# A change to a kernel

A Trainium2 kernel in Tile for eight cores. Each change is traced through the code before it is run; then its result is given, and at the end why.

## The inputs

From the reference program:

~~~python
kernel_name = 'mk_macaron_d1_jaxref_r8_ae27de'
~~~

The reference program's inputs, by name, type and shape, before any split over the cores:

~~~text
L0_attn_hidden_states: bfloat16 [4, 256, 512]
L0_attn_Wqkv: bfloat16 [512, 544]
L0_attn_Wo: bfloat16 [512, 512]
L0_ffn_router_w: bfloat16 [512, 16]
L0_ffn_router_b: bfloat16 [16]
L0_ffn_router_bias: bfloat16 [16]
L0_ffn_ew1: bfloat16 [16, 512, 128]
L0_ffn_eb1: bfloat16 [16, 128]
L0_ffn_ew2: bfloat16 [16, 512, 128]
L0_ffn_eb2: bfloat16 [16, 128]
L0_ffn_ew3: bfloat16 [16, 128, 512]
L0_ffn_eb3: bfloat16 [16, 512]
L0_ffn_sw1: bfloat16 [512, 256]
L0_ffn_sb1: bfloat16 [256]
L0_ffn_sw2: bfloat16 [512, 256]
L0_ffn_sb2: bfloat16 [256]
L0_ffn_sw3: bfloat16 [256, 512]
L0_ffn_sb3: bfloat16 [512]
~~~

## The kernel

This version passes the check below. Lines that stand in the diff are not repeated here, as marked.

~~~python
import numpy as np
import concourse.bass as bass
from concourse import mybir
from concourse.libnrt import PhysicalAddress, logical_to_physical_core_id
from concourse.kernels.custom_comms.operand import get_peer_info
BF = mybir.dt.bfloat16
F32 = mybir.dt.float32
I32 = mybir.dt.int32
ACT = mybir.ActivationFunctionType
# ... lines 10 to 51 stand in the diff
def kernel(tc, ins, outs):
# ... lines 53 to 80 stand in the diff
        nc.scalar.dma_start(out=rbias[:], in_=i["router_bias"].unsqueeze(0).to_broadcast([128, 16]))
        brow = cst.tile([36, 128], BF, name="brow")
        nc.scalar.dma_start(out=brow[0:16, :], in_=i["eb1"][:])
# ... lines 84 to 89 stand in the diff
        nc.sync.dma_start(out=sw2[:], in_=i["sw2"].rearrange("(p c) n -> p c n", c=4))
        sw3 = cst.tile([128, 2, 512], BF, name="sw3")
        nc.sync.dma_start(out=sw3[:], in_=i["sw3"].rearrange("(c p) n -> p c n", c=2))
        b3 = cst.tile([17, 512], BF, name="b3")
        nc.sync.dma_start(out=b3[0:16, :], in_=i["eb3"][:])
        nc.sync.dma_start(out=b3[16:17, :], in_=i["sb3"].unsqueeze(0))
# ... lines 96 to 111 stand in the diff
        def load_slot(s, e):
            d = bass.ds(e, 1)
            nc.sync.dma_start(out=s1[s][:].unsqueeze(1), in_=i["ew1"][d].rearrange("e (p c) n -> p e c n", c=4))
            nc.sync.dma_start(out=s2[s][:].unsqueeze(1), in_=i["ew2"][d].rearrange("e (p c) n -> p e c n", c=4))
            nc.sync.dma_start(out=s3[s][:].unsqueeze(1), in_=i["ew3"][d].rearrange("e p n -> p e n"))
        ones_r = cst.tile([1, 128], BF, name="ones_r")
# ... lines 118 to 123 stand in the diff
        nc.scalar.activation(warm[:], mhalf[0:1, :], ACT.Exp)
        wqe = cst.tile([128, 4, 8, 4, 32], BF, name="wqe")
        wke = cst.tile([128, 4, 4, 32], BF, name="wke")
        nc.vector.memset(wqe[:], 0.0)
        nc.vector.memset(wke[:], 0.0)
        def expand_weights():
# ... lines 130 to 142 stand in the diff
            bp = ps_a.tile([128, 36], BF, name="bp", tag="a")
# ... lines 144 to 150 stand in the diff
            nc.vector.bn_aggr(out=mv[:], in_=st[:])
            rstd = wk.tile([128, 1], F32, name="rstd")
            ve = wk.tile([128, 1], F32, name="ve")
            nc.vector.tensor_scalar(ve[:], mv[:, 1:2], 1e-5, None, ALU.add)
            nc.gpsimd.tensor_tensor(rstd[:], ve[:], mhalf[:], ALU.pow)
            xn = wk.tile([128, 512], BF, name="xn")
            nc.vector.tensor_scalar(xn[:], xt, mv[:, 0:1], rstd[:], ALU.subtract, ALU.mult)
            tp = ps_a.tile([128, 4, 128], BF, name="tp", tag="a")
# ... lines 159 to 177 stand in the diff
                hmm(hp, lambda c: sw1[:, c, 128 * sh:128 * sh + 128], lambda c: sw2[:, c, 128 * sh:128 * sh + 128])
                shp.append(hp)
            nmax = wk.tile([128, 1], F32, name="nmax")
            nc.vector.tensor_reduce(nmax[:], lg[:], AX.X, ALU.max, negate=True)
            ex = wk.tile([128, 16], F32, name="ex")
            sm = wk.tile([128, 1], F32, name="sm")
            nc.scalar.activation(ex[:], lg[:], ACT.Exp, bias=nmax[:], scale=1.0, accum_out=sm[:])
            rs = wk.tile([128, 1], F32, name="rs")
            nc.vector.reciprocal(rs[:], sm[:])
            sc = wk.tile([128, 16], F32, name="sc")
            nc.vector.scalar_tensor_tensor(sc[:], ex[:], rs[:], rbias[:], ALU.mult, ALU.add)
            gm = wk.tile([128, 8], F32, name="gm")
            nc.gpsimd.memset(gm[:, 4:8], -1e30)
            nc.vector.tensor_reduce(gm[:, 0:4], sc[:].rearrange("t (g e) -> t g e", g=4), AX.X, ALU.max)
            g8 = wk.tile([128, 8], F32, name="g8")
            nc.vector.max(g8[:], gm[:])
            pen = wk.tile([128, 4], F32, name="pen")
            nc.vector.tensor_scalar(pen[:], gm[:, 0:4], g8[:, 1:2], -1e30, ALU.is_lt, ALU.mult)
            ms = wk.tile([128, 16], F32, name="ms")
            nc.vector.tensor_tensor(
                ms[:].rearrange("t (g e) -> t g e", g=4),
                sc[:].rearrange("t (g e) -> t g e", g=4),
                pen[:].unsqueeze(2).to_broadcast([128, 4, 4]),
                ALU.add,
            )
            m8 = wk.tile([128, 8], F32, name="m8")
# ... lines 204 to 210 stand in the diff
            k8 = wk.tile([1, 8], F32, name="k8")
            nc.vector.max(k8[:], key[:])
            a8 = wk.tile([1, 8], F32, name="a8")
            nc.vector.tensor_scalar(a8[:], k8[:], 16.0, -16.0, ALU.is_ge, ALU.mult)
            ei = wk.tile([1, 12], I32, name="ei")
            nc.vector.tensor_tensor(ei[:, 0:6], a8[:, 0:6], k8[:, 0:6], ALU.add)
            nc.vector.tensor_copy(ei[:, 6:8], k8[:, 4:8:2])
            eng = [ENG.Activation, ENG.PE, ENG.DVE, ENG.SP, ENG.Pool]
            why = "values are built in 0..31 by the kernel from clamped counts"
            _, ev = nc.values_load_multi_w_load_instructions(ei[0:1, 0:8], engines=eng, min_val=0, max_val=31, skip_runtime_bounds_check_because=why)
            E = [nc.s_assert_within(v, 0, 15, skip_runtime_bounds_check_because=why) for v in ev[0:6]]
            if not resident:
                for s in range(6):
                    load_slot(s, E[s])
            gate = wk.tile([128, 17], BF, name="gate")
            nc.gpsimd.memset(gate[:, 16:17], 1.0)
            nc.vector.scalar_tensor_tensor(gate[:, 0:16], ms[:], m8[:, 1:2], sc[:], ALU.is_ge, ALU.mult)
            def act(hp, b1, b1h, b2, g, w3t, start):
                s = wk.tile([128, 128], F32, name="s", bufs=3)
                nc.scalar.activation(s[:], hp[:, 0:128], ACT.Tanh, bias=b1h, scale=0.5)
                u = wk.tile([128, 128], F32, name="u", bufs=3)
                h = wk.tile([128, 128], BF, name="h", bufs=3)
                if g is not None:
                    nc.vector.scalar_tensor_tensor(u[:], s[:], 1.0, g, ALU.add, ALU.mult)
                else:
                    nc.vector.tensor_scalar(u[:], s[:], 1.0, None, ALU.add)
                nc.vector.scalar_tensor_tensor(u[:], hp[:, 128:256], b2, u[:], ALU.add, ALU.mult)
                nc.vector.scalar_tensor_tensor(h[:], hp[:, 0:128], b1, u[:], ALU.add, ALU.mult)
                nc.tensor.matmul(y, h[:], w3t, start=start, stop=False)
            for sh in range(2):
                act(shp[sh], bT[:, 16 + sh:17 + sh], bTh[:, 16 + sh:17 + sh], bT[:, 34 + sh:35 + sh], None, sw3[:, sh, :], sh == 0)
            def expert(s, e):
                d = bass.ds(e, 1)
                hp = ps_a.tile([128, 384], F32, name="hp", tag="a")
                if resident:
                    hmm(hp, lambda c: w1[:, d, c, :].squeeze(1), lambda c: w2[:, d, c, :].squeeze(1))
                else:
                    hmm(hp, lambda c: s1[s][:, c, :], lambda c: s2[s][:, c, :])
                nc.tensor.matmul(hp[:, 256:384], gate[:, d].to_broadcast([128, 128]), ident, start=True, stop=True)
                act(hp, bT[:, d], bTh[:, d], bT[:, bass.ds(e + 18, 1)], hp[:, 256:384],
                    w3[:, d, :].squeeze(1) if resident else s3[s][:], False)
            for s in range(4):
                expert(s, E[s])
            with tc.If(ev[6] >= 16):
                kk = wk.tile([1, 16], F32, name="kk")
                nc.vector.match_replace(kk[:], k8[:], key[:], -1.0)
                k8b = wk.tile([1, 8], F32, name="k8b")
                nc.vector.max(k8b[:], kk[:])
                nc.vector.tensor_tensor(ei[:, 8:10], a8[:, 6:8], k8[:, 6:8], ALU.add)
                nc.vector.tensor_copy(ei[:, 10:11], k8b[:, 0:1])
                _, ev2 = nc.values_load_multi_w_load_instructions(ei[0:1, 8:11], engines=eng, min_val=0, max_val=31, skip_runtime_bounds_check_because=why)
                E2 = [nc.s_assert_within(v, 0, 15, skip_runtime_bounds_check_because=why) for v in ev2[0:2]]
                if not resident:
                    for s in range(2):
                        load_slot(6 + s, E2[s])
                for s in range(4, 6):
                    expert(s, E[s])
                with tc.If(ev[7] >= 16):
                    for s in range(2):
                        expert(6 + s, E2[s])
                    with tc.If(ev2[2] >= 16):
                        a8b = wk.tile([1, 8], F32, name="a8b")
                        nc.vector.tensor_scalar(a8b[:], k8b[:], 16.0, -16.0, ALU.is_ge, ALU.mult)
                        eib = wk.tile([1, 8], I32, name="eib")
                        nc.vector.tensor_tensor(eib[:], a8b[:], k8b[:], ALU.add)
                        with tc.For_i(0, 8, 1) as it:
                            _, (e,) = nc.values_load_multi_w_load_instructions(eib[0:1, bass.ds(it, 1)], engines=eng, min_val=0, max_val=15, skip_runtime_bounds_check_because=why)
# ... lines 278 to 384 stand in the diff
                if me != 0:
                    pa = PhysicalAddress.from_phys(logical_to_physical_core_id(base, arm.node_id_4), node_id=arm.node_id_4)
                    pi = get_peer_info(arm.pa, pa)
                    cc.remote_dma(every[:, me, :], yo[:], remote_sem=s_y, **_peer(pi))
                else:
                    n = 0
                    for m in range(1, 8):
# ... lines 392 to 398 stand in the diff
~~~

## The check

Each version is built for the chip and then run in the instruction-level simulator with its race detector on. The run must end, and the outputs must be finite and agree with the reference within bounds. A version can fail by a data race, a semaphore race, a deadlock, NaN or inf, wrong values, a read of memory that it has not written, or a refusal by the build. The simulator fills memory that was never written with NaN and refuses most reads of bytes that still belong to an earlier tile. Tile gives a tile its slot at its first write; tiles of one tag take their slots in the order in which the code first writes them, while other ready work may be reordered; a deadlock over slots is found when the kernel is built.

## Change 1, to the kernel above

~~~diff
--- before.py
+++ after.py
@@ -10,42 +10,58 @@
 ALU = mybir.AluOpType
 AX = mybir.AxisListType
 ENG = mybir.EngineType
-NEG = -30000.0
-RES = False
+NEG = -1.0e30
+BIG = 3.0e38
+QMAX = 3.3
+KMAX = 0.57
+OKMIN = 128
 def input_shard_spec():
-    return {"L0_attn_hidden_states": (("core_a", "core_b"), "hbm", None)}
+    return {"L0_attn_hidden_states": (("core_a", "core_b"), None, None)}
 def _bf(a):
     import ml_dtypes
     return np.asarray(a, dtype=np.float32).astype(ml_dtypes.bfloat16)
 def _consts():
     slopes = (2.0 ** -0.25) ** np.arange(1, 33, dtype=np.float64)
+    n = np.arange(128)
     qc = np.zeros((2, 8, 128), np.float32)
-    kown = np.zeros((2, 128), np.float32)
-    ksend = np.zeros((2, 2, 128), np.float32)
+    kc = np.zeros((2, 2, 128), np.float32)
     for g in range(4):
         b = 32 * g
         for c in range(8):
-            s = np.float32(slopes[g * 8 + c])
+            s = np.float32(slopes[c * 4 + g])
             hi = np.float32(_bf(s)); mid = np.float32(_bf(s - hi)); lo = np.float32(_bf(s - hi - mid))
             qc[0, c, b + 16], qc[0, c, b + 17], qc[0, c, b + 18] = hi, mid, lo
             qc[1, c, b + 19] = -hi
-            qc[0, c, b + 20] = 1.0
-        kown[0, b + 16:b + 19] = 1.0
-        kown[1, b + 19] = 1.0
-        for par in range(2):
-            ksend[par, 0, b + 16:b + 19] = 1.0
-            ksend[par, 1, b + 16:b + 19] = -128.0
-            ksend[par, 1, b + 19] = 1.0
-            ksend[par, 1, b + 20] = NEG if par == 1 else 0.0
-    rows = np.stack([np.arange(128), np.ones(128)]).astype(np.float32)
-    qrows = np.stack([np.ones(128), np.arange(128)]).astype(np.float32)
-    small = np.concatenate([qc.reshape(2, 1024), kown, rows, qrows], axis=1)
+        for r in range(2):
+            kc[r, 0, b + 16:b + 19] = 1.0
+            kc[r, 1, b + 16:b + 19] = r
+            kc[r, 1, b + 19] = 1.0
+    krows = np.stack([2 * n, np.ones(128)]).astype(np.float32)
+    small = np.zeros((8, 896), np.float32)
+    for c4 in range(4):
+        for q in range(2):
+            small[2 * c4 + q, 0:128] = qc[q, c4]
+            small[2 * c4 + q, 128:256] = qc[q, 4 + c4]
+            small[2 * c4 + q, 256 + 128 * c4:384 + 128 * c4] = (np.ones(128), n + np.where(n < 64, 63, 127))[q]
+    small[0:2, 768:896] = krows
     ident = np.eye(128, dtype=np.float32)
-    j = np.arange(128)
-    mask = np.where(j[:, None] <= j[None, :], 0.0, NEG).astype(np.float32)
-    big = np.concatenate([ident, mask], axis=1)
-    iota16 = np.tile(np.arange(16, dtype=np.float32)[None], (1, 1))
-    return _bf(small), _bf(ksend.reshape(4, 128)), _bf(big), iota16
+    clip = np.zeros((2, 128, 2, 64), np.float32)
+    add = np.full((2, 128, 4, 64), NEG, np.float32)
+    j = np.arange(64)
+    for r in range(2):
+        own = j[:, None] <= j[None, :]
+        oth = (j[:, None] <= j[None, :]) if r == 1 else (j[:, None] < j[None, :])
+        clip[r, :, 0] = np.concatenate([own, oth]) * BIG
+        clip[r, :, 1] = np.concatenate([oth, own]) * BIG
+        for col, (first, isown) in enumerate(((0, 1), (0, 0), (64, 0), (64, 1))):
+            kp = 2 * (first + j) + (r if isown else 1 - r)
+            add[r, :, col, :] = np.where(kp[None, :] <= 2 * n[:, None] + r, 0.0, NEG)
+    iota16 = np.arange(16, dtype=np.float32)[None]
+    lim = np.full((128, 4), 1000.0, np.float32)
+    lim[n % 32 < 16] = [QMAX, -QMAX, KMAX, -KMAX]
+    lim[:, 1::2] = -lim[:, 0::2]
+    return (_bf(small), _bf(kc.reshape(4, 128)), _bf(ident), _bf(clip.reshape(256, 128)),
+            _bf(add.reshape(256, 256)), iota16, lim)
 def _peer(pi):
     pid, rid, mask = (getattr(pi, f) for f in ("peer_pid", "peer_routing_id", "peer_dma_mask"))
     return dict(pid=pid, routing_id=rid, dma_engine_mask=mask)
@@ -53,28 +69,25 @@
     nc = tc.nc
     i = {k.replace("L0_ffn_", "").replace("L0_attn_", ""): v[:] for k, v in ins.items()}
     out = outs[0][:]
-    small_np, ksend_np, big_np, iota_np = _consts()
-    small_d = nc.inline_tensor(small_np, name="c_small")
-    ksend_d = nc.inline_tensor(ksend_np, name="c_ksend")
-    big_d = nc.inline_tensor(big_np, name="c_big")
-    iota_d = nc.inline_tensor(iota_np, name="c_iota")
+    small_d, kc_d, ident_d, clip_d, add_d, iota_d, lim_d = (
+        nc.inline_tensor(a, name=f"c_{n}") for n, a in zip(("small", "kc", "ident", "clip", "add", "iota", "lim"), _consts()))
     pid_sp = nc.sync.partition_id()
     from contextlib import ExitStack
     with ExitStack() as es:
         P = lambda name, bufs=1, **k: es.enter_context(tc.tile_pool(name=name, bufs=bufs, **k))
         cst = P("cst")
         wk = P("wk", 2)
-        ps_a = P("ps_a", 3, space=bass.MemoryType.PSUM)
+        ps_a = P("ps_a", 5, space=bass.MemoryType.PSUM)
+        ps_w = P("ps_w", 1, space=bass.MemoryType.PSUM)
         ps_y = P("ps_y", 1, space=bass.MemoryType.PSUM)
-        ps_s = P("ps_s", 2, space=bass.MemoryType.PSUM)
         x_in = cst.tile([128, 512], BF, name="x_in")
-        nc.sync.dma_start(out=x_in[:], in_=i["hidden_states"][0])
-        big = cst.tile([128, 256], BF, name="big")
-        nc.scalar.dma_start(out=big[:], in_=big_d[:])
-        ident = big[:, 0:128]
-        maskt = big[:, 128:256]
+        par = pid_sp % 2
+        nc.sync.dma_start(out=x_in[:].unsqueeze(1), in_=i["hidden_states"][0].rearrange("(i r) n -> i r n", r=2)[:, bass.ds(par, 1), :])
+        ident_t = cst.tile([128, 128], BF, name="ident_t")
+        nc.scalar.dma_start(out=ident_t[:], in_=ident_d[:])
+        ident = ident_t[:]
         rw = cst.tile([128, 4, 16], BF, name="rw")
-        nc.sync.dma_start(out=rw[:], in_=i["router_w"].rearrange("(p c) e -> p c e", c=4))
+        nc.scalar.dma_start(out=rw[:], in_=i["router_w"].rearrange("(p c) e -> p c e", c=4))
         rb = cst.tile([1, 16], BF, name="rb")
         nc.scalar.dma_start(out=rb[:], in_=i["router_b"].unsqueeze(0))
         rbias = cst.tile([128, 16], BF, name="rbias")
@@ -84,6 +97,8 @@
         nc.scalar.dma_start(out=brow[16:18, :], in_=i["sb1"].rearrange("(e n) -> e n", n=128))
         nc.scalar.dma_start(out=brow[18:34, :], in_=i["eb2"][:])
         nc.scalar.dma_start(out=brow[34:36, :], in_=i["sb2"].rearrange("(e n) -> e n", n=128))
+        lim = cst.tile([128, 4], F32, name="lim")
+        nc.scalar.dma_start(out=lim[:], in_=lim_d[:])
         sw1 = cst.tile([128, 4, 256], BF, name="sw1")
         nc.sync.dma_start(out=sw1[:], in_=i["sw1"].rearrange("(p c) n -> p c n", c=4))
         sw2 = cst.tile([128, 4, 256], BF, name="sw2")
@@ -96,16 +111,24 @@
         wqkv = cst.tile([128, 4, 544], BF, name="wqkv")
         nc.sync.dma_start(out=wqkv[:], in_=i["Wqkv"].rearrange("(p c) n -> p c n", c=4))
         wo = cst.tile([128, 4, 512], BF, name="wo")
-        small = cst.tile([2, 1408], BF, name="small")
+        small = cst.tile([8, 896], BF, name="small")
         nc.sync.dma_start(out=small[:], in_=small_d[:])
-        ksend = cst.tile([2, 128], BF, name="ksend")
-        par = pid_sp % 2
-        nc.sync.dma_start(out=ksend[:], in_=ksend_d[bass.ds(par * 2, 2), :])
+        kc = cst.tile([2, 128], BF, name="kc")
+        nc.sync.dma_start(out=kc[:], in_=kc_d[bass.ds(par * 2, 2), :])
         iota = cst.tile([1, 16], F32, name="iota")
         nc.sync.dma_start(out=iota[:], in_=iota_d[:])
+        clip = cst.tile([128, 2, 64], BF, name="clip")
+        nc.sync.dma_start(out=clip[:].rearrange("p c q -> p (c q)"), in_=clip_d[bass.ds(par * 128, 128), :])
+        addm = cst.tile([128, 256], BF, name="addm")
         w1 = cst.tile([128, 16, 4, 128], BF, name="w1")
         w2 = cst.tile([128, 16, 4, 128], BF, name="w2")
         w3 = cst.tile([128, 16, 512], BF, name="w3")
+        def load_experts(a, b):
+            s = slice(a, b)
+            nc.sync.dma_start(out=w1[:, s], in_=i["ew1"][s].rearrange("e (p c) n -> p e c n", c=4))
+            nc.sync.dma_start(out=w2[:, s], in_=i["ew2"][s].rearrange("e (p c) n -> p e c n", c=4))
+            nc.sync.dma_start(out=w3[:, s], in_=i["ew3"][s].rearrange("e p n -> p e n"))
+        load_experts(0, 4)
         s1 = [cst.tile([128, 4, 128], BF, name=f"s1_{s}") for s in range(9)]
         s2 = [cst.tile([128, 4, 128], BF, name=f"s2_{s}") for s in range(9)]
         s3 = [cst.tile([128, 512], BF, name=f"s3_{s}") for s in range(9)]
@@ -118,6 +141,8 @@
         nc.vector.memset(ones_r[:], 1.0)
         ones = cst.tile([128, 128], BF, name="ones")
         nc.vector.memset(ones[:], 1.0)
+        zeros = cst.tile([128, 272], BF, name="zeros")
+        nc.gpsimd.memset(zeros[:], 0.0)
         mhalf = cst.tile([128, 1], F32, name="mhalf")
         nc.vector.memset(mhalf[:], -0.5)
         warm = cst.tile([1, 1], F32, name="warm")
@@ -130,13 +155,20 @@
             for k in range(4):
                 nc.gpsimd.tensor_copy(
                     wqe[:, k, :, :, 0:16],
-                    wqkv[:, k, 0:512].rearrange("p (g c d) -> p c g d", g=4, c=8),
+                    wqkv[:, k, 0:512].rearrange("p (c g d) -> p c g d", g=4, c=8),
                 )
             for g in range(4):
                 nc.gpsimd.tensor_scalar(wke[:, :, g, 0:16], wqkv[:, :, 512:528], 0.25, None, ALU.mult)
         every = cst.tile([128, 8, 512], BF, name="every")
-        kv_in = cst.tile([128, 144], BF, name="kv_in")
-        kv_out = cst.tile([128, 144], BF, name="kv_out")
+        kxu = cst.tile([128, 288], BF, name="kxu")
+        nc.gpsimd.memset(kxu[:], 0.0)
+        kx = cst.tile([128, 288], BF, name="kx")
+        kv_out = cst.tile([128, 160], BF, name="kv_out")
+        pb = [cst.tile([128, 2, 4, 128], BF, name=f"pb{n}") for n in range(4)]
+        for t in pb:
+            nc.gpsimd.memset(t[:, :, :, 0:64], 0.0)
+        vo = cst.tile([128, 2, 17], BF, name="vo")
+        nc.gpsimd.memset(vo[:, :, 16:17], 1.0)
         bT = cst.tile([128, 36], F32, name="bT")
         bTh = cst.tile([128, 18], F32, name="bTh")
         def bias_columns():
@@ -144,7 +176,7 @@
             nc.tensor.transpose(bp[:], brow[:], ident[0:36, 0:36])
             nc.vector.tensor_copy(bT[:], bp[:])
             nc.vector.tensor_scalar(bTh[:], bp[:, 0:18], 0.5, None, ALU.mult)
-        def layernorm_T(xt, tag):
+        def layernorm_T(xt, wrap=False):
             st = wk.tile([128, 6], F32, name="st")
             nc.vector.bn_stats(out=st[:], in_=xt)
             mv = wk.tile([128, 2], F32, name="mv")
@@ -159,19 +191,21 @@
             v = xn[:].rearrange("t (p c) -> t c p", c=4)
             for c in range(4):
                 nc.tensor.transpose(tp[:, c, :], v[:, c, :], ident)
-            xT = wk.tile([128, 4, 128], BF, name="xT")
-            nc.vector.tensor_copy(xT[:, 0:2, :], tp[:, 0:2, :])
-            nc.scalar.copy(xT[:, 2:4, :], tp[:, 2:4, :])
+            xT = wk.tile([128, 4, 192], BF, name="xT")
+            nc.vector.tensor_copy(xT[:, 0:2, 0:128], tp[:, 0:2, :])
+            nc.scalar.copy(xT[:, 2:4, 0:128], tp[:, 2:4, :])
+            if wrap:
+                nc.vector.tensor_copy(xT[:, :, 128:192], tp[:, :, 0:64])
             return xT
         def ffn(xT, y, resident):
-            lg = ps_a.tile([128, 16], F32, name="lg", tag="a")
+            lg = ps_w.tile([128, 16], F32, name="lg", tag="w")
             nc.tensor.matmul(lg[:], ones_r[:], rb[:], start=True, stop=False)
             for c in range(4):
-                nc.tensor.matmul(lg[:], xT[:, c, :], rw[:, c, :], start=False, stop=(c == 3))
+                nc.tensor.matmul(lg[:], xT[:, c, 0:128], rw[:, c, :], start=False, stop=(c == 3))
             def hmm(hp, lhs1, lhs2):
                 for m, lhs in enumerate((lhs1, lhs2)):
                     for c in range(4):
-                        nc.tensor.matmul(hp[:, 128 * m:128 * m + 128], lhs(c), xT[:, c, :], start=(c == 0), stop=(c == 3))
+                        nc.tensor.matmul(hp[:, 128 * m:128 * m + 128], lhs(c), xT[:, c, 0:128], start=(c == 0), stop=(c == 3))
             shp = []
             for sh in range(2):
                 hp = ps_a.tile([128, 384], F32, name="hp", tag="a")
@@ -204,7 +238,7 @@
             nc.vector.max(m8[:], ms[:])
             msk = wk.tile([128, 16], BF, name="msk")
             nc.vector.tensor_scalar(msk[:], ms[:], m8[:, 1:2], 16.0, ALU.is_ge, ALU.mult)
-            cnt = ps_a.tile([128, 16], F32, name="cnt", tag="a")
+            cnt = ps_w.tile([128, 16], F32, name="cnt", tag="w")
             nc.tensor.matmul(cnt[:], ones[:], msk[:], start=True, stop=True)
             key = wk.tile([1, 16], F32, name="key")
             nc.vector.scalar_tensor_tensor(key[:], cnt[0:1, :], 16.0, iota[:], ALU.min, ALU.add)
@@ -278,107 +312,177 @@
                             if not resident:
                                 load_slot(8, e)
                             expert(8, e)
-            gtp = ps_a.tile([17, 128], BF, name="gtp", tag="a")
+            gtp = ps_w.tile([17, 128], BF, name="gtp", tag="w")
             nc.tensor.transpose(gtp[:], gate[:], ident)
             gT = wk.tile([17, 128], BF, name="gT")
             nc.vector.tensor_scalar(gT[:], gtp[:], 2.0, None, ALU.mult)
             nc.tensor.matmul(y, gT[:], b3[:], start=False, stop=True)
         groups = [list(range(8))]
-        with tc.collective(replica_groups=groups, shared_outs=[every[:], kv_in[:]], sems=2) as cc:
+        with tc.collective(replica_groups=groups, shared_outs=[every[:], kxu[:, 64:208]], sems=2) as cc:
             s_kv, s_y = cc.sems
-            xT0 = layernorm_T(x_in[:], "0")
+            xT0 = layernorm_T(x_in[:])
             bias_columns()
             expand_weights()
-            y0 = ps_y.tile([128, 512], F32, name="y0", tag="y")
-            ffn(xT0, y0[:], False)
+            y0 = ps_y.tile([128, 2, 512], F32, name="y0", tag="y")[:, 0, :]
+            ffn(xT0, y0, False)
             nc.sync.dma_start(out=wo[:], in_=i["Wo"].rearrange("(c p) n -> p c n", c=4))
-            for q in range(4 if RES else 0):
-                s = slice(4 * q, 4 * q + 4)
-                nc.sync.dma_start(out=w1[:, s], in_=i["ew1"][s].rearrange("e (p c) n -> p e c n", c=4))
-                nc.sync.dma_start(out=w2[:, s], in_=i["ew2"][s].rearrange("e (p c) n -> p e c n", c=4))
-                nc.sync.dma_start(out=w3[:, s], in_=i["ew3"][s].rearrange("e p n -> p e n"))
+            load_experts(4, 10)
             x1 = cst.tile([128, 512], F32, name="x1")
-            nc.vector.scalar_tensor_tensor(x1[:], y0[:], 0.25, x_in[:], ALU.mult, ALU.add)
-            xT1 = layernorm_T(x1[:], "1")
-            qc = small[:, 0:1024].rearrange("k (c r) -> k c r", c=8)
-            kown = small[:, 1024:1152]
-            krows = small[:, 1152:1280]
-            qrows = small[:, 1280:1408]
-            kp = ps_a.tile([128, 3, 128], F32, name="kp", tag="a")
-            for v, kc in enumerate((ksend[:], kown)):
+            nc.vector.scalar_tensor_tensor(x1[:], y0, 0.25, x_in[:], ALU.mult, ALU.add)
+            krows = small[0:2, 768:896]
+            kp = ps_a.tile([128, 128], F32, name="kp", tag="a")
+            nc.tensor.matmul(kp[:], kc[:], krows, start=True, stop=False)
+            qps = []
+            for hf in range(2):
+                qp = ps_a.tile([128, 4, 128], F32, name="qp", tag="a")
+                nc.tensor.matmul(qp[:].rearrange("p c q -> p (c q)"), small[:, 128 * hf:128 * hf + 128], small[:, 256:768], start=True, stop=False)
+                qps.append(qp)
+            xT1 = layernorm_T(x1[:], True)
+            for c in range(4):
+                nc.tensor.matmul(kp[:], wke[:, c].rearrange("p g d -> p (g d)"), xT1[:, c, 0:128], start=False, stop=(c == 3))
+            vp = ps_a.tile([128, 2, 16], F32, name="vp", tag="a")
+            for v in (1, 0):
                 for c in range(4):
-                    nc.tensor.matmul(kp[:, v, :], wke[:, c].rearrange("p g d -> p (g d)"), xT1[:, c, :], start=(c == 0), stop=False)
-                nc.tensor.matmul(kp[:, v, :], kc, krows, start=False, stop=True)
-            for c in range(4):
-                nc.tensor.matmul(kp[:, 2, 0:16], xT1[:, c, :], wqkv[:, c, 528:544], start=(c == 0), stop=(c == 3))
-            nc.vector.tensor_copy(kv_out[:, 0:128], kp[:, 0, :])
-            nc.vector.tensor_copy(kv_out[:, 128:144], kp[:, 2, 0:16])
+                    nc.tensor.matmul(vp[:, v, :], xT1[:, c, 64 * v:64 * v + 128], wqkv[:, c, 528:544], start=(c == 0), stop=(c == 3))
+            nc.vector.tensor_copy(kv_out[:].rearrange("p (b x) -> p b x", x=80)[:, :, 0:64], kp[:].rearrange("p (b x) -> p b x", x=64))
+            nc.scalar.copy(kv_out[:, 64:80], vp[:, 1, :])
             for arm in tc.SwitchCoreId([ENG.Pool]):
                 me = arm.logical % 8
                 base = arm.logical - me
                 pa = PhysicalAddress.from_phys(logical_to_physical_core_id(base + (me ^ 1), arm.node_id_4), node_id=arm.node_id_4)
                 pi = get_peer_info(arm.pa, pa)
-                cc.remote_dma(kv_in[:], kv_out[:], remote_sem=s_kv, **_peer(pi))
-            cc.wait_inc(s_kv, 16, acquire=[kv_in[:]])
-            kxo = cst.tile([128, 128], BF, name="kxo")
-            nc.scalar.copy(kxo[:], kp[:, 1, :])
-            vo = cst.tile([128, 2, 17], BF, name="vo")
-            nc.vector.memset(vo[:, :, 16:17], 1.0)
-            nc.vector.tensor_copy(vo[:, 0, 0:16], kp[:, 2, 0:16])
-            nc.vector.tensor_copy(vo[:, 1, 0:16], kv_in[:, 128:144])
+                cc.remote_dma(kxu[:, 64:208], kv_out[:, 0:144], remote_sem=s_kv, **_peer(pi))
+            nc.vector.tensor_copy(kxu[:, 0:64], kv_out[:, 0:64])
+            nc.vector.tensor_copy(kxu[:, 208:272], kv_out[:, 80:144])
+            nc.vector.tensor_copy(vo[0:64, 0, 0:16], vp[0:64, 0, :])
+            nc.vector.tensor_copy(vo[64:128, 1, 0:16], vp[64:128, 0, :])
             qx = cst.tile([128, 8, 128], BF, name="qx")
+            qxu = cst.tile([128, 8, 128], BF, name="qxu")
             for hf in range(2):
-                qp = ps_a.tile([128, 4, 128], F32, name="qp", tag="a")
-                for cc4 in range(4):
-                    c8 = hf * 4 + cc4
+                for c4 in range(4):
                     for c in range(4):
-                        nc.tensor.matmul(qp[:, cc4, :], wqe[:, c, c8].rearrange("p g d -> p (g d)"), xT1[:, c, :], start=(c == 0), stop=False)
-                    nc.tensor.matmul(qp[:, cc4, :], qc[:, c8, :], qrows, start=False, stop=True)
-                if hf == 0:
-                    nc.vector.tensor_copy(qx[:, 0:4, :], qp[:])
-                else:
-                    nc.scalar.copy(qx[:, 4:8, :], qp[:])
-            av = ps_y.tile([128, 2, 512], F32, name="av", tag="av")
+                        nc.tensor.matmul(qps[hf][:, c4, :], wqe[:, c, 4 * hf + c4].rearrange("p g d -> p (g d)"), xT1[:, c, 0:128], start=False, stop=(c == 3 and c4 == 3))
+                nc.vector.tensor_scalar(qx[:, 4 * hf:4 * hf + 4, :], qps[hf][:], lim[:, 0:1], lim[:, 1:2], ALU.min, ALU.max)
+                nc.scalar.copy(qxu[:, 4 * hf:4 * hf + 4, :], qps[hf][:])
+            cc.wait_inc(s_kv, 16, acquire=[kxu[:, 64:208]])
+            nc.vector.tensor_scalar(kx[:, 0:272], kxu[:, 0:272], lim[:, 2:3], lim[:, 3:4], ALU.min, ALU.max)
+            nc.vector.tensor_copy(vo[64:128, 0, 0:16], kxu[64:128, 128:144])
+            nc.vector.tensor_copy(vo[0:64, 1, 0:16], kxu[0:64, 128:144])
+            gatek = cst.tile([1, 8], BF, name="gatek")
+            nc.sync.dma_start(out=gatek[:], in_=kxu[0:1, 64:72])
+            load_experts(10, 16)
+            nc.sync.dma_start(out=addm[:], in_=add_d[bass.ds(par * 128, 128), :])
+            ka = kx[:, 0:128]
+            kb = kx[:, 144:272]
+            av = ps_y.tile([128, 2, 512], F32, name="av", tag="y")
             for hf in range(2):
+                nc.tensor.matmul(av[:, hf, 0:272], ident, zeros[:], start=True, stop=False)
+            pa_t = [cst.tile([128, 4, 128], BF, name=f"pa{n}") for n in range(8)]
+            rc = cst.tile([128, 2, 16], F32, name="rc")
+            an = cst.tile([128, 2, 16, 16], BF, name="an")
+            anf = an[:].rearrange("t b h d -> t (b h d)")
+            aT = cst.tile([128, 4, 128], BF, name="aT")
+            def scores(hf):
+                sa = []
                 for g in range(4):
                     r = slice(32 * g, 32 * g + 32)
-                    p_t = []
-                    for ch, kt in enumerate((kxo, kv_in)):
-                        sp = ps_s.tile([128, 512], F32, name="sp", tag="s")
-                        if ch == 0:
-                            nc.tensor.matmul(sp[:], ident, maskt.unsqueeze(1).to_broadcast([128, 4, 128]), start=True, stop=False)
-                        nc.tensor.matmul(sp[:], kt[r, 0:128], qx[r, 4 * hf:4 * hf + 4, :].rearrange("p c t -> p (c t)"), start=(ch == 1), stop=True)
-                        pt = wk.tile([128, 4, 128], BF, name="pt", bufs=4)
-                        nc.scalar.activation(pt[:].rearrange("p c t -> p (c t)"), sp[:], ACT.Exp)
-                        p_t.append(pt)
-                    for k in range(4):
-                        h = g * 8 + hf * 4 + k
-                        o = av[:, h // 16, (h % 16) * 17:(h % 16) * 17 + 17]
-                        for ch in range(2):
-                            nc.tensor.matmul(o, p_t[ch][:, k, :], vo[:, ch, :], start=(ch == 0), stop=(ch == 1))
-            rc = wk.tile([128, 2, 16], F32, name="rc")
-            an = wk.tile([128, 2, 16, 16], BF, name="an")
-            for b in range(2):
-                vv = av[:, b, 0:272].rearrange("t (h d) -> t h d", d=17)
-                nc.vector.reciprocal(rc[:, b, :], vv[:, :, 16])
-                nc.vector.tensor_tensor(an[:, b], vv[:, :, 0:16], rc[:, b, :].unsqueeze(2).to_broadcast([128, 16, 16]), ALU.mult)
-            atp = ps_a.tile([128, 4, 128], BF, name="atp", tag="a")
-            anf = an[:].rearrange("t b h d -> t (b h d)")
-            for c in range(4):
-                nc.tensor.transpose(atp[:, c, :], anf[:, 128 * c:128 * c + 128], ident)
-            aT = wk.tile([128, 4, 128], BF, name="aT")
-            nc.vector.tensor_copy(aT[:, 0:2, :], atp[:, 0:2, :])
-            nc.scalar.copy(aT[:, 2:4, :], atp[:, 2:4, :])
-            wop = ps_a.tile([128, 512], F32, name="wop", tag="a")
-            for c in range(4):
-                nc.tensor.matmul(wop[:], aT[:, c, :], wo[:, c, :], start=(c == 0), stop=(c == 3))
+                    sp = ps_a.tile([128, 4, 128], F32, name="sp", tag="a")
+                    nc.tensor.matmul(sp[:], ka[r], qx[r, 4 * hf:4 * hf + 4, :], start=True, stop=True)
+                    sa.append(sp)
+                sb = [ps_a.tile([128, 2, 4, 64], F32, name="sb", tag="a") for _ in range(2)]
+                for g in (0, 2, 1, 3):
+                    r = slice(32 * g, 32 * g + 32)
+                    nc.tensor.matmul(sb[g // 2][:, g % 2], kb[r], qx[r, 4 * hf:4 * hf + 4, 64:128], start=True, stop=True)
+                for g in range(4):
+                    p = pa_t[4 * hf + g]
+                    nc.scalar.activation(p[:], sa[g][:], ACT.Exp)
+                    nc.vector.tensor_tensor(p[:, :, 0:64], p[:, :, 0:64], clip[:, 0:1, :].to_broadcast([128, 4, 64]), ALU.min)
+                for n in range(2):
+                    p = pb[2 * hf + n]
+                    v = p[:].rearrange("k g c q -> k (g c) q")[:, :, 64:128]
+                    nc.scalar.activation(v, sb[n][:].rearrange("k g c q -> k (g c) q"), ACT.Exp)
+                    nc.vector.tensor_tensor(v, v, clip[:, 1:2, :].to_broadcast([128, 8, 64]), ALU.min)
+            def pv(hf):
+                for ch in range(2):
+                    for g in range(4):
+                        for c4 in range(4):
+                            hl = c4 * 4 + g
+                            p = pa_t[4 * hf + g][:, c4, :] if ch == 0 else pb[2 * hf + g // 2][:, g % 2, c4, :]
+                            nc.tensor.matmul(av[:, hf, 17 * hl:17 * hl + 17], p, vo[:, ch, :], start=False, stop=(ch == 1 and g == 3 and c4 == 3))
+            def norm(hf):
+                vv = av[:, hf, 0:272].rearrange("t (h d) -> t h d", d=17)
+                nc.vector.reciprocal(rc[:, hf, :], vv[:, :, 16])
+                nc.vector.tensor_tensor(an[:, hf], vv[:, :, 0:16], rc[:, hf, :].unsqueeze(2).to_broadcast([128, 16, 16]), ALU.mult)
+            def out_proj(hf, wop):
+                atp = ps_a.tile([128, 2, 128], BF, name="atp", tag="a")
+                for c in range(2):
+                    nc.tensor.transpose(atp[:, c, :], anf[:, 128 * (2 * hf + c):128 * (2 * hf + c) + 128], ident)
+                nc.vector.tensor_copy(aT[:, 2 * hf:2 * hf + 2, :], atp[:])
+                for c in (2 * hf, 2 * hf + 1):
+                    nc.tensor.matmul(wop, aT[:, c, :], wo[:, c, :], start=(c == 0), stop=(c == 3))
+            scores(0)
+            scores(1)
+            pv(0)
+            norm(0)
+            wop = ps_w.tile([128, 512], F32, name="wop", tag="w")
+            out_proj(0, wop[:])
+            pv(1)
+            norm(1)
+            qkm = wk.tile([128, 2], F32, name="qkm")
+            nc.vector.tensor_reduce(qkm[:, 0:1], qxu[:], AX.XY, ALU.max, apply_absolute_value=True)
+            nc.vector.tensor_reduce(qkm[:, 1:2], kxu[:].rearrange("p (b x) -> p b x", x=144)[:, :, 0:128], AX.XY, ALU.max, apply_absolute_value=True)
+            ok1 = wk.tile([128, 32], F32, name="ok1")
+            rcf = rc[:].rearrange("t b h -> t (b h)")
+            nc.vector.tensor_scalar(ok1[:], rcf, 1e-30, None, ALU.is_ge)
+            ok2 = wk.tile([128, 34], BF, name="ok2")
+            nc.vector.tensor_tensor(ok2[:, 32:34], qkm[:], lim[:, 0:4:2], ALU.is_le)
+            nc.vector.scalar_tensor_tensor(ok2[:, 0:32], rcf, 1e30, ok1[:], ALU.is_le, ALU.mult)
+            okp = ps_a.tile([128, 34], F32, name="okp", tag="a")
+            nc.tensor.matmul(okp[:], ones[:], ok2[:], start=True, stop=True)
+            out_proj(1, wop[:])
+            oki = wk.tile([1, 1], F32, name="oki")
+            nc.vector.tensor_reduce(oki[:], okp[0:1, :], AX.X, ALU.min)
+            okn = wk.tile([1, 1], I32, name="okn")
+            nc.vector.tensor_copy(okn[:], oki[:])
+            _, (okv,) = nc.values_load_multi_w_load_instructions(
+                okn[0:1, 0:1], engines=[ENG.PE, ENG.Activation, ENG.DVE, ENG.Pool, ENG.SP], min_val=0, max_val=128,
+                skip_runtime_bounds_check_because="a count of 128 rows")
+            with tc.If(okv < OKMIN):
+                with tc.For_i(0, 8, 1) as it:
+                    qf = wk.tile([128, 128], BF, name="qf")
+                    nc.vector.tensor_copy(qf[:], qxu[:, bass.ds(it, 1), :].squeeze(1))
+                    for g in range(4):
+                        r = slice(32 * g, 32 * g + 32)
+                        fs = ps_a.tile([128, 256], F32, name="fs", tag="a")
+                        lq = qf[r, :]
+                        nc.tensor.matmul(fs[:, 0:128], lq, kxu[r, 0:128], start=True, stop=True)
+                        nc.tensor.matmul(fs[:, 128:256], lq, kxu[r, 144:272], start=True, stop=True)
+                        fm = wk.tile([128, 256], F32, name="fm")
+                        nc.vector.tensor_tensor(fm[:], fs[:], addm[:], ALU.add)
+                        mx = wk.tile([128, 1], F32, name="mx")
+                        nc.vector.tensor_reduce(mx[:], fm[:], AX.X, ALU.max, negate=True)
+                        fp = wk.tile([128, 256], BF, name="fp")
+                        nc.scalar.activation(fp[:], fm[:], ACT.Exp, bias=mx[:], scale=1.0)
+                        ft = ps_a.tile([128, 2, 128], BF, name="ft", tag="a")
+                        for n in range(2):
+                            nc.tensor.transpose(ft[:, n, :], fp[:, 128 * n:128 * n + 128], ident)
+                        fpt = wk.tile([128, 2, 128], BF, name="fpt")
+                        nc.vector.tensor_copy(fpt[:], ft[:])
+                        fo = ps_a.tile([128, 17], F32, name="fo", tag="a")
+                        for n in range(2):
+                            nc.tensor.matmul(fo[:], fpt[:, n, :], vo[:, n, :], start=(n == 0), stop=(n == 1))
+                        fr = wk.tile([128, 1], F32, name="fr")
+                        nc.vector.reciprocal(fr[:], fo[:, 16:17])
+                        nc.vector.tensor_scalar(anf[:, bass.ds(it * 64 + 16 * g, 16)], fo[:, 0:16], fr[:], None, ALU.mult)
+                out_proj(0, wop[:])
+                out_proj(1, wop[:])
             x2 = cst.tile([128, 512], F32, name="x2")
             nc.vector.tensor_tensor(x2[:], wop[:], x1[:], ALU.add)
-            xT2 = layernorm_T(x2[:], "2")
-            y2 = ps_y.tile([128, 512], F32, name="y2", tag="y")
-            ffn(xT2, y2[:], RES)
+            xT2 = layernorm_T(x2[:])
+            y2 = ps_y.tile([128, 2, 512], F32, name="y2", tag="y")[:, 0, :]
+            ffn(xT2, y2, True)
             yo = cst.tile([128, 512], BF, name="yo")
-            nc.vector.scalar_tensor_tensor(yo[:], y2[:], 0.25, x2[:], ALU.mult, ALU.add)
+            nc.vector.scalar_tensor_tensor(yo[:], y2, 0.25, x2[:], ALU.mult, ALU.add)
             for arm in tc.SwitchCoreId([ENG.Pool]):
                 me = arm.logical % 8
                 base = arm.logical - me
@@ -392,7 +496,8 @@
                         p2 = PhysicalAddress.from_phys(logical_to_physical_core_id(base + m, arm.node_id_4), node_id=arm.node_id_4)
                         n += bin(_peer(get_peer_info(p2, arm.pa))["dma_engine_mask"]).count("1")
                     cc.wait_inc(s_y, n, acquire=[every[:]])
-            of = out.rearrange("b (h p) n -> p (b h) n", p=128)
+            of = out.rearrange("b (i r) n -> i b r n", r=2)
             with tc.If(pid_sp == 0):
-                nc.sync.dma_start(out=of[:, 0, :], in_=yo[:])
-                nc.sync.dma_start(out=of[:, 1:8, :], in_=every[:, 1:8, :])
+                nc.sync.dma_start(out=of[:, 0, 0, :], in_=yo[:])
+                nc.sync.dma_start(out=of[:, 0, 1, :], in_=every[:, 1, :])
+                nc.sync.dma_start(out=of[:, 1:4], in_=every[:, 2:8, :].rearrange("p (b r) n -> p b r n", r=2))
~~~

### Trace

1. Hunks, in order.
 - Constants: parity-interleaved tokens, `qc`/`kc`, block-diagonal `small` [8, 896], `clip`, `add`, `lim`.
 - Pools: `ps_a` goes from 3 to 5 buffers, `ps_w` has 1, `ps_y` has one tag `y`; `ps_s` is gone.
 - Loads: `x_in` by parity, `lim`, `clip`, `addm`, `load_experts` into `w1..w3`.
 - Setup: `zeros`, memsets of `kxu`, `pb` and `vo`.
 - `layernorm_T`: `xT` gets 192 columns with `wrap`.
 - `ffn`: `lg`, `cnt`, `gtp` move to tag `w`.
 - Attention: new exchange through `kxu[:, 64:208]`, unnormalised exponentials with clipping, `ok` count, a fallback under `If`.
 - Second `ffn` is resident; output layout is interleaved.

2. PSUM banks. `ps_a` has 5 × 2 KiB (`sp` and `sb` fill 2 KiB exactly), `ps_w` 1, and `ps_y` one 4 KiB tile of 2 banks. The total is 8 of 8, so it fits.

3. SBUF. `w1`, `w2`, `w3` are now written: 16 KiB each per partition. Staging slots are 27 KiB, `pa_t` and `pb` 8 KiB each, `every` and `wqe` 8 KiB each. The growth leaves the sum far below 208 KiB.

4. Do the tag-`a` slots lock before attention? First writes run `kp`, `qp`, `qp`, the `tp` of `layernorm_T(x1[:], True)`, then `vp`: five live tiles, five slots. No sixth is asked for before the `kp`, `tp` and `vp` readers can run.

5. Slots in `scores(0)`: `sp` g=0..3 and `sb[0]` take five. `sb[1]` is first written at g=2 and needs `sa[0]` released. Its reader, `nc.scalar.activation(p[:], sa[g][:], ACT.Exp)`, depends only on the g=0 matmul already issued, so PE waits for ACT and ACT waits for nothing later. No cycle.

6. Tag `w`: `lg`, `cnt`, `gtp`, then `wop`, whose last reader is `x2`, then `lg` again. Tag `y`: `y0` is last read by `x1` before `av` is zeroed, and `av` is last read by `norm(1)` before `y2`. Both are sequential.

7. Exchange layout. `kv_out` holds K 0:64 at 0:64, V at 64:80, K 64:128 at 80:144; 144:160 is unwritten and the send stops at 144. It lands as peer K-first at 64:128, V at 128:144, peer K-last at 144:208. Own K fills 0:64 and 208:272. Thus `ka` is own-first, peer-first, and `kb` is peer-last, own-last, as `clip` orders them.

8. V rows. `vp[:, 1, :]` reads `xT1` columns 64:192, tokens 64..127 then 0..63; `wrap` writes 128:192. The receiver puts rows 64:128 (tokens 0..63) in `vo[64:128, 0]` and rows 0:64 (tokens 64..127) in `vo[0:64, 1]`. Own halves fill the others, and column 16 is set to one. All of `vo` is written.

9. Could the peer's write meet the local memset of `kxu`? The memset is traced before `with tc.collective(...)`, which names that range in `shared_outs`. The ready handshake itself is not printed. The own-K copies at 0:64 and 208:272 do not overlap the received range, and readers follow `cc.wait_inc(s_kv, 16, acquire=[kxu[:, 64:208]])`.

10. Magnitudes. The largest slope is about 0.84. Query 0 with key 0 gives 0.84 × (0 − 63) = −53; a masked key reaches about +54, and the clamped product adds at most 16 × 3.3 × 0.57 = 30. exp(84) is about 3e36, finite, and `ALU.min` with 0 removes masked entries. Key positions up to 255 are exact in bf16, and the query shift is common to all keys of its row.

11. Accumulation in `qps`: one `start=True` over all 512 columns, then `start=False` slices add. `av` likewise begins with zeros over 272 columns. `vp` closes v=1 before v=0 starts; the second start clears bits, not data.

12. Heads: the slope index `c * 4 + g` matches `(c g d)`, and `hl = c4 * 4 + g` gives head 16·hf + hl. Output `of[:, 1:4]` takes cores 2..7 as (batch, parity). These agree.

13. Guard and fallback: a normal `ok2` gives counts of 128, so `okv < OKMIN` is false. In the fallback each g has its own `fs`, and `out_proj(0, ...)` restarts `wop`.

14. Row tiles in `scores`. `sp` gives each g its own bank. The other product is `nc.tensor.matmul(sb[g // 2][:, g % 2], kb[r], qx[r, 4 * hf:4 * hf + 4, 64:128], ...)` in order 0, 2, 1, 3. K is 32, from partitions 0, 64, 32, 96. Bank `sb[0]` receives row tiles 0 and 32; bank `sb[1]` receives 64 and 96. Each write covers 256 fp32 columns on all four quadrants.

15. Does anything separate the pairs? For `sb[0]` in `scores(0)`, g=2 waits for a slot through the Exp of `sa[0]`; if g=1 sits behind it in the queue, that pair is probably spread in time. For `sb[1]`, only g=1 lies between g=2 and g=3. The Trainium skill on the TensorEngine puts different row groups about 4 ns apart and overlapping, while 256 columns stream for over 100 ns. In-order completion does not stop the overlap.

16. Do the disjoint columns `g % 2` close it? The Trainium skill on PSUM says two TensorE writes from different row tiles of one tiling mode into one bank and quadrant raise the collision from 4 columns up, and that software must order them. Within one PSUM tile, two TensorE instructions get queue order only, which is insufficient across row tiles. No printed line makes g=3 wait for g=2 to complete. The order 0, 2, 1, 3 merely inserts one matmul.

17. Resident experts: `w1[:, d, c, :].squeeze(1)` has shape [128, 128], and three `load_experts` calls cover 0:4, 4:10 and 10:16. Every expert is written before `y2`. `gatek` is written and never read.

18. Weighing: layout, masks, slots, magnitudes and initialisation close. The unclosed place is `sb`, above all g=2 against g=3 in `sb[1]`, a bank conflict reached on the ordinary path in each `scores` call. The handshake of step 9 is weaker as a suspicion. The forecast is a PSUM bank conflict, with real doubt only about whether the overlap is seen in the run.

Verdict before the run: it fails with a data race (chance of passing: 46 in 100).

### Result

The version failed with a data race.

~~~text
concourse.bass_interp.WorkerRaceCondition: Worker process crashed during simulation: 1 (exit code 1), 2 (exit code 1), 5 (exit code 1), 6 (exit code 1), 7 (exit code 1)
Worker 1 raised bass_rust.PsumBankConflict: PSUM bank conflict (core 0): PE WRITE(sb_1214) and the earlier PE WRITE(sb_1214) both use PSUM bank 2, partitions 0-31, and nothing orders them: the earlier instruction is PE instruction #258 and engine PE is only synchronized with PE instructions through #250. PSUM collision: two Tensor Engine matmuls from different row tiles (stationary operands at SBUF partitions 0 and 32, tiling mode 32x128) write the same PSUM bank quadrant (partitions 0-127 and 0-127) without ordering. The PE array runs different row tiles of one tiling mode concurrently; on tr [cut]
Prior Instruction I-1216 :  PE Matmult wait:S[Activation_88]>=18 out=[dt.float32@sb_1214_set:[[512, 128], [1, 256]]] in=[dt.bfloat16@qx_1144_set+64:[[1024, 32], [128, 4], [1, 64]], dt.bfloat16@kx_199_set+144:[[288, 32], [1, 128]]] start_tensor_calc=True stop_tensor_calc=True tile_size=(32, 128) tile_position=(0, 0) ldweights=False  layer=timed_kernel
Current Instruction I-1218 :  PE Matmult out=[dt.float32@sb_1214_set+256:[[512, 128], [1, 256]]] in=[dt.bfloat16@qx_1144_set+32832:[[1024, 32], [128, 4], [1, 64]], dt.bfloat16@kx_199_set+9360:[[288, 32], [1, 128]]] start_tensor_calc=True stop_tensor_calc=True tile_size=(32, 128) tile_position=(32, 0) ldweights=False  update:S[PE_88]+=2 layer=timed_kernel
Prior Instruction Traceback:
File "kernel.py", line 423, in kernel
scores(0)
File "kernel.py", line 395, in scores
nc.tensor.matmul(sb[g // 2][:, g % 2], kb[r], qx[r, 4 * hf:4 * hf + 4, 64:128], start=True, stop=True)
~~~

## Trying a fix

Steps 14 to 16 found it. The message names the pair in `sb[0]`: g=0 and g=1, at partitions 0 and 32 (9360 = 32 × 288 + 144). PE is synchronized only through #250, before #258. Each g needs its own PSUM tile, as `sp` has.

~~~diff
--- before.py
+++ after.py
@@ -390,17 +390,16 @@
                     nc.tensor.matmul(sp[:], ka[r], qx[r, 4 * hf:4 * hf + 4, :], start=True, stop=True)
                     sa.append(sp)
-                sb = [ps_a.tile([128, 2, 4, 64], F32, name="sb", tag="a") for _ in range(2)]
+                sb = [ps_a.tile([128, 4, 64], F32, name="sb", tag="a") for _ in range(4)]
                 for g in (0, 2, 1, 3):
                     r = slice(32 * g, 32 * g + 32)
-                    nc.tensor.matmul(sb[g // 2][:, g % 2], kb[r], qx[r, 4 * hf:4 * hf + 4, 64:128], start=True, stop=True)
+                    nc.tensor.matmul(sb[g][:], kb[r], qx[r, 4 * hf:4 * hf + 4, 64:128], start=True, stop=True)
                 for g in range(4):
                     p = pa_t[4 * hf + g]
                     nc.scalar.activation(p[:], sa[g][:], ACT.Exp)
                     nc.vector.tensor_tensor(p[:, :, 0:64], p[:, :, 0:64], clip[:, 0:1, :].to_broadcast([128, 4, 64]), ALU.min)
-                for n in range(2):
-                    p = pb[2 * hf + n]
-                    v = p[:].rearrange("k g c q -> k (g c) q")[:, :, 64:128]
-                    nc.scalar.activation(v, sb[n][:].rearrange("k g c q -> k (g c) q"), ACT.Exp)
-                    nc.vector.tensor_tensor(v, v, clip[:, 1:2, :].to_broadcast([128, 8, 64]), ALU.min)
+                for g in (0, 2, 1, 3):
+                    v = pb[2 * hf + g // 2][:, g % 2, :, 64:128]
+                    nc.scalar.activation(v, sb[g][:], ACT.Exp)
+                    nc.vector.tensor_tensor(v, v, clip[:, 1:2, :].to_broadcast([128, 4, 64]), ALU.min)
             def pv(hf):
                 for ch in range(2):
~~~

Live tiles never share a bank, so no two row tiles meet in one; a reused slot waits for the Exp that read it. The tag still has five slots, but `scores` now writes eight tiles, so three `sb` tiles wait for `sa` readers. Those Exps need only earlier matmuls, hence no cycle. PSUM stays at 8 banks. The main risk is a later fault that the first one hid, in the exchange or the numbers. Chance of passing: 75 in 100.

The patched version passed the check.

The run confirms that separate `sb` tiles remove the reported conflict; the patched version was not run on a chip. The patch cures the fault for `sb[1]` as well. It gives up packing two head groups into one bank: a `scores` call now writes eight tag-`a` tiles instead of six, with four Exps on `sb` instead of two. "Each g needs its own PSUM tile" is too strong, since an explicit wait would also do.

## Why change 1 failed

The rule comes from the Trainium skill's PSUM page: matmuls from different row tiles of one tiling mode may not write one bank and quadrant together, and software must order them. Disjoint columns do not help. Before the change each group and chunk had its own `sp` of 512 fp32 columns, a whole bank, and a reused slot waited for the Exp that read it.

The fault is real on silicon wherever the two writes overlap: the PSUM page measures error 1004 from 4 columns per matmul, and these write 256.

The trace in hindsight. The forecast was right. Step 14 set up the pairs and step 16 decided it, with the bank rule and no printed ordering line.

Step 15 leans the wrong way in "that pair is probably spread in time": that very pair is reported, because nothing orders it, and distance in time is not an order. The message prints a wait on the earlier write and none on the later one. A wait for the Exp of `sa[0]` shows only that `sa[0]`'s matmul ended, not that the first write to `sb[0]` did.

Step 18 is off in "above all g=2 against g=3 in `sb[1]`": the pair named is g=0 and g=1 in `sb[0]`. The conflict in `sb[1]` follows from the code, but the run stopped before naming it.

Step 9 rested on a handshake that is not printed. The patch leaves that exchange alone, and the pass of the patched version speaks for it in the simulator only.

To carry over. When scores for several 32-row groups are packed into one PSUM tile, check whether matmuls from different row tiles write the same bank and quadrant. Queue order and disjoint columns do not separate them, so give each row tile its own bank, or make the later write wait until the earlier one has completed.
